# A change to a kernel

A Trainium2 kernel in raw Bass. Each change is traced through the code before it is run; then its result is given, and at the end why.

## The inputs

From the reference program:

~~~python
kernel_name = 'mk_xattn_ffn_d4_seqx_r8_4d8c52'
~~~

The reference program's inputs, by name, type and shape:

~~~text
x: float32 [2, 256, 128]
ctx_1024: float32 [2, 512, 128]
fside_BxS2_0: float32 [2, 512]
L0_xattn_w_out: float32 [128, 128]
L0_xattn_b_out: float32 [128]
L0_ffn_Wg: float32 [128, 8]
L0_ffn_alpha: float32 [8]
L0_ffn_ln_w: float32 [8, 128]
L0_ffn_ln_b: float32 [8, 128]
L0_ffn_fc1_w: float32 [8, 128, 512]
L0_ffn_fc1_b: float32 [8, 512]
L0_ffn_fc2_w: float32 [8, 512, 128]
L0_ffn_fc2_b: float32 [8, 128]
L1_xattn_Wq: float32 [128, 128]
L1_xattn_bq: float32 [128]
L1_xattn_Wk: float32 [128, 128]
L1_xattn_bk: float32 [128]
L1_xattn_Wv: float32 [128, 128]
L1_xattn_bv: float32 [128]
L1_xattn_Wo: float32 [128, 128]
L1_xattn_bo: float32 [128]
L1_ffn_index_b: int32 [256]
L1_ffn_index_t: int32 [256]
L1_ffn_sw1: float32 [64, 128]
L1_ffn_sb1: float32 [64]
L1_ffn_sw2: float32 [64, 128]
L1_ffn_sb2: float32 [64]
L1_ffn_sw3: float32 [128, 64]
L1_ffn_sb3: float32 [128]
L1_ffn_s_ln_g: float32 [64]
L1_ffn_s_ln_b: float32 [64]
L1_ffn_sg_w: float32 [1, 128]
L1_ffn_sg_b: float32 [1]
L1_ffn_eg_w: float32 [8, 128]
L1_ffn_eg_b: float32 [8]
L1_ffn_exp_bias: float32 [8]
L1_ffn_ew1: float32 [8, 64, 128]
L1_ffn_eb1: float32 [8, 64]
L1_ffn_ew2: float32 [8, 64, 128]
L1_ffn_eb2: float32 [8, 64]
L1_ffn_ew3: float32 [8, 128, 64]
L1_ffn_eb3: float32 [8, 128]
L1_ffn_sel_ln_g: float32 [64]
L1_ffn_sel_ln_b: float32 [64]
L2_xattn_Wq: float32 [128, 128]
L2_xattn_Wk: float32 [128, 128]
L2_xattn_Wv: float32 [128, 128]
L2_ffn_clip_x: float32 [1]
L2_ffn_clip_down: float32 [1]
L2_ffn_w_gate: float32 [352, 128]
L2_ffn_w_up: float32 [352, 128]
L2_ffn_w_down: float32 [128, 352]
L3_xattn_Wq: float32 [128, 16, 64]
L3_xattn_bq: float32 [16, 64]
L3_xattn_Wk: float32 [128, 16, 64]
L3_xattn_bk: float32 [16, 64]
L3_xattn_Wv: float32 [128, 16, 64]
L3_xattn_bv: float32 [16, 64]
L3_xattn_Wo: float32 [16, 64, 128]
L3_xattn_bo: float32 [128]
L3_ffn_ln1_w: float32 [128]
L3_ffn_ln2_w: float32 [128]
L3_ffn_wqkv: float32 [192, 128]
L3_ffn_wo: float32 [128, 128]
L3_ffn_gate_w: float32 [8, 128]
L3_ffn_w13: float32 [8, 512, 128]
L3_ffn_w2: float32 [8, 128, 256]
~~~

## The kernel

This version passes the check below. Parts that the changes do not touch are left out, as marked.

~~~python
from contextlib import ExitStack
import numpy as np
import concourse.bass as bass
from concourse import mybir
F32 = mybir.dt.float32
BF16 = mybir.dt.bfloat16
I32 = mybir.dt.int32
U32 = mybir.dt.uint32
ALU = mybir.AluOpType
ACT = mybir.ActivationFunctionType
AX_X = mybir.AxisListType.X
ABSMAX = bass.bass_isa.ReduceOp.absmax
P = 128
NT = 4
T = NT * P
B = 2
SQ = T // B
SK = 512
NK = B * SK
KT = NK // P
H = 16
HD = 8
NPART = 3
PAD = 96
MROW = PAD + 4 * NPART
PROWS = NPART * HD
MAXR = 4 * NPART
ROWS_A = MAXR + NPART * PROWS
VW = 32
# ... lines 30 to 43 left out
CONST = dict(ident=P, mask_n=P, mask_t=P, cos=NT * HD, sin=NT * HD, tokpos=2, eidx=E)
COLS = dict(ln0_w=E, ln0_b=E, fc1_b=E * 4, gcol=5, bq3=8, bk3=8, rms1=1, rms2=1, bq1=1, bk1=1, maskk=KT,
            bsel=5 * NU, fc2_b=P, b9=P)
ROWS = dict(bo0=P, alpha=E, bv1=P, bo1=P, gb=NU, ebias=E, bo3=P,
# ... lines 48 to 53 left out
def columns(widths):
    at, out = 0, {}
    for name, width in widths.items():
        out[name] = (at, at + width)
        at += width
    return out, at
def mega_kernel(nc, d, out_dram):
    ctx = ExitStack()
    with ctx:
        def sb(name, shape, dt=F32):
            return ctx.enter_context(nc.sbuf_tensor(name, shape, dt))
        def sem(name):
            return ctx.enter_context(nc.semaphore(name))
        def pack(name, widths):
            at, width = columns(widths)
            t = sb(name, [P, width])
            return t, {k: t[:, a:b] for k, (a, b) in at.items()}
        const_t, C = pack("const_t", CONST)
        cols_t, CB = pack("cols_t", COLS)
        rows_t, RB = pack("rows_t", ROWS)
# ... lines 74 to 81 stand in the diff
        Vaug = VX[:, 0:4096].rearrange("p (k h w) -> p k h w", k=KT, h=H)
        w12 = VX[:, 4096:4096 + NU * P]
        b12 = VX[:, 5888:5888 + NU * P]
        w3s = VX[:, 5248:5248 + 5 * P].rearrange("p (u n) -> p u n", u=5)
# ... lines 86 to 92 stand in the diff
        Q3 = FC[:, 0:4096].rearrange("p (r t) -> p r t", r=8)
        w13 = FC[:, 0:4096].rearrange("p (e f) -> p e f", e=E)
# ... lines 95 to 108 left out
        V2 = FC[:, 5632:6656].rearrange("p (k n) -> p k n", k=KT)
# ... lines 110 to 119 left out
        K4 = FC[:, 6144:7168].bitcast(BF16).rearrange("p (h t) -> p h t", h=KV3)
        V4 = FC[:, 7168:7680].rearrange("p (t h w) -> p t h w", t=NT, h=KV3)
        ZT = PR[:, 0:5 * T].rearrange("p (r t) -> p r t", r=5)
# ... lines 123 to 130 left out
        scr = sb("scr", [P, 4 * T])
        lnT = scr[:, 0:T]
# ... lines 133 to 143 stand in the diff
        identb = sb("identb", [P, P], BF16)
        maskb = sb("maskb", [P, 2, P], BF16)
        onesel = sb("onesel", [P, 4, P], BF16)
# ... lines 147 to 153 left out
        mp = sb("mp", [P, 2, 2, NPART, 4], BF16)
# ... lines 155 to 167 left out
        combT = sb("combT", [NU, T])
# ... lines 169 to 171 left out
        ps = ctx.enter_context(nc.psum_tensor("ps", [P, 8, 512], F32))
        def bank(b, n=1):
# ... lines 174 to 184 stand in the diff
            ot_turned o_ready onat_turned onatT_ready proj_ready x_ready
            k1_ready k1_read v1_ready v1_read logit_ready comb_ready comb_turned combT_ready hd_ready
# ... lines 187 to 196 left out
        S = {n: sem(n) for n in names}
        s = type("Sems", (), S)
        block = ctx.enter_context(nc.Block())
        tiles = []
        for t in range(NT):
            tiles += [("4", t, KV3), ("r", t, H)]
        lots = []
        lots_till = []
        for n, (_, _, heads) in enumerate(tiles):
# ... lines 206 to 214 left out
        UNIT = [0, 32, 64, 64 + 16]
        TURNS = [0, 1, 2, 3, 4, 5, 7, 9, 10]
        def lot_bank(n):
            return 3 + n % 4
        def groups(a, g):
# ... lines 220 to 228 stand in the diff
            j, done = {nc.gpsimd: (0, s.rep_pool), nc.scalar: (1, s.rep_act), nc.vector: (2, s.rep_dve)}[eng]
            at = {"4": 160 * t + P, "r": 160 * t}[kind]
            eng.wait_ge(s.parts_ready, NPART * (n // 4) + j + 1)
# ... lines 232 to 234 left out
            to = v[:, :, j, :, :] if kind == "r" else v[:, :, :, j, :]
            src = parts[:, j, at:at + heads * HD].rearrange("p (h o c) -> p h o c", h=heads, o=1)\
                .to_broadcast([P, heads, 3, HD])
            i = eng.copy(to, src) if eng is nc.scalar else eng.tensor_copy(to, src)
            i.then_inc(done, 1)
        def spread_and_stack(eng, to_spread, to_stack):
            odd, done = (1, s.stack_act) if eng is nc.scalar else (0, s.stack_dve)
            def stack_lots(tile):
                for n, (tl, h0, nh) in enumerate(lots):
                    if tl == tile and n % 2 == odd:
                        eng.wait_ge(s.rep_turned, n + 1)
                        stack_copy(eng, n, tl, h0, nh).then_inc(done, 1)
# ... lines 247 to 253 left out
        MROW0 = [0, 0, PAD]
# ... lines 255 to 257 left out
        LAG = 2
        PV3 = 4 + LAG
# ... lines 260 to 263 left out
        def pair3(n):
            g, c, qt = n // 4, n // 2 % 2, n % 2
            b, h0 = group_heads(2, g)
            return g, c, qt, h0 // 2 + c, b
# ... lines 268 to 278 left out
        @block.sync
        def _(sp):
# ... lines 281 to 319 stand in the diff
            sp.dma_start(wb_t[:, :], d["w_b"]).then_inc(s.ld_wb, 16)
            sp.dma_start(fc1, d["fc1"]).then_inc(s.ld_fc1, 16)
            sp.dma_start(fc2, d["fc2"]).then_inc(s.ld_fc2, 16)
            sp.dma_start(w12, d["w12"]).then_inc(s.ld_w12, 16)
            sp.dma_start(w3s, d["w3s"]).then_inc(s.ld_w3s, 16)
            sp.dma_start(b12, d["b12"]).then_inc(s.ld_b12, 16)
# ... lines 326 to 334 stand in the diff
            for b in range(B):
                store_queries(1, b)
                load_queries(1, b)
            sp.dma_start(W3, d["w3"]).then_inc(s.ld_w3, 16)
            sp.wait_ge(s.pv3_ready, G)
            sp.dma_start(w13, d["w13"]).then_inc(s.ld_w13, 16)
            sp.dma_start(w2e, d["w2e"]).then_inc(s.ld_w2e, 16)
            sp.wait_ge(s.y_added, 2 * E)
            sp.dma_start(out_dram, x[:, :, :]).then_inc(s.stored, 16)
            sp.wait_ge(s.stored, 16)
        @block.gpsimd
        def _(pool):
            chain = [0]
            def link(ins):
# ... lines 349 to 360 stand in the diff
                pool.tensor_tensor(rstd[:, 0:NT], ve[:, 0:NT], nhalf[:, 0:NT], ALU.pow)\
                    .then_inc(s.rstd_ready, 1)
# ... lines 363 to 371 stand in the diff
            pool.tensor_copy(Vaug[:, :, :, 0:HD], CTXN.rearrange("p k (h c) -> p k h c", h=H))\
# ... lines 373 to 380 stand in the diff
                pool.wait_ge(s.v3_act, 2 * k + 2)
                link(pool.tensor_tensor(V3[:, k, :], V3[:, k, :], RB["bv3"], ALU.add))
                pool.tensor_scalar(V3[:, k, :], V3[:, k, :], CB["maskk"][:, k:k + 1], None, ALU.mult)\
                    .then_inc(s.v3_biased, 1)
            def quantise(dst, src, inv, tmp):
                link(pool.tensor_scalar(tmp, src, inv, ROUND, ALU.mult, ALU.add))
                link(pool.tensor_scalar(tmp, tmp, -ROUND, QMAX, ALU.add, ALU.min))
                return pool.tensor_scalar(dst, tmp, -QMAX - 1.0, None, ALU.max)
# ... lines 389 to 405 left out
            for k in range(3, KT):
                bias_values(k)
            rstd_of(8)
# ... lines 409 to 415 stand in the diff
        @block.scalar
        def _(act):
            def ln_out(k):
                act.wait_ge(s.xn_turned, TURNS.index(k) + 1)
                dst = zT if k == 2 else lnT
                if k in (9, 10):
                    w = CB["rms1"] if k == 9 else CB["rms2"]
                    act.activation(dst[:, :], bank(0), ACT.Copy, scale=w).then_inc(s.lnT_ready, 1)
                else:
                    act.copy(dst[:, :], bank(0)).then_inc(s.lnT_ready, 1)
            def attention(a):
                scale = SCALES[a]
                for step in range(G + 5):
                    g = step - 2
                    n_units = (UNIT[a + 1] - UNIT[a]) // G
                    for part in range(2):
                        if 0 <= g < G:
                            for u in range(part * n_units // 2, (part + 1) * n_units // 2):
                                n = UNIT[a] + g * n_units + u
                                act.wait_ge(s.st_ready, n + 1)
# ... lines 436 to 441 left out
                        if part == 0 and 0 <= step - 1 < G:
                            m = groups(a, step - 1)
# ... lines 444 to 450 stand in the diff
                        m = groups(a, step - 3)
# ... lines 452 to 454 left out
                        act.copy(OT[:, (m % 2) * SQ:(m % 2 + 1) * SQ], bank(7)[:, (m % 2) * SQ:(m % 2 + 1) * SQ])\
# ... lines 456 to 462 left out
            def attention3():
                for n in range(PAIRS3 + LAG):
                    m = n - LAG
                    for half in range(2):
                        if m >= 0:
                            g, c, qt, _, _ = pair3(m)
# ... lines 469 to 471 left out
                            to = PRg[:, g % 2, (2 * c + half) * 1024:(2 * c + half + 1) * 1024]\
                                .rearrange("p (k q) -> p k q", k=4)
                            act.copy(to[:, :, qt * P:(qt + 1) * P],
                                     bank(T_BANKS[half]).rearrange("p (k q) -> p k q", k=4))\
                                .then_inc(s.pt3_ready, 1)
                        if n < PAIRS3:
# ... lines 478 to 481 left out
                            act.activation(P3[:, i % 8, :], bank(S_BANKS[n % 2][half]), ACT.Exp,
# ... lines 483 to 485 left out
                        queries3(n + 2)
# ... lines 487 to 495 stand in the diff
            ln_out(1)
# ... lines 497 to 520 left out
            def values3(n0, n1):
                for n in range(n0, n1):
                    k, half = n // 2, n % 2
                    act.wait_ge(s.v3_ready, n + 1)
                    act.copy(V3[:, k, half * 512:(half + 1) * 512], bank(v3_bank(n))).then_inc(s.v3_act, 1)
# ... lines 526 to 535 left out
            for n in range(4):
                act.wait_ge(s.kv2_ready, n + 1)
                to = KT2[:, n * 512:(n + 1) * 512] if n < 2 else \
                    V2[:, 4 * n - 8:4 * n - 4, :].rearrange("p k n -> p (k n)")
                act.copy(to, bank(6 + n % 2)).then_inc(s.kv2_read, 1)
# ... lines 541 to 551 left out
            act.wait_ge(s.ld_rows, 16)
# ... lines 553 to 563 left out
            for n in range(3):
                act.wait_ge(s.wq_turned, n + 1)
                if n < 2:
                    i = act.copy(wgT[:, n, :, :].rearrange("p c n -> p (c n)"), bankb(1 + n)[:, 0:3 * P])
                else:
                    act.copy(wdT[:, 0:2, :].rearrange("p c n -> p (c n)"), bankb(3)[:, 0:2 * P])
                    i = act.copy(wdT[0:I2R, 2, :], bankb(3)[0:I2R, 2 * P:3 * P])
# ... lines 571 to 573 left out
            act.copy(xqT[:, :], bankb(0)[:, 0:T]).then_inc(s.xqT_ready, 1)
# ... lines 575 to 585 left out
            queries3(0)
# ... lines 587 to 593 stand in the diff
            ln_out(10)
# ... lines 595 to 604 left out
        def _(dve):
# ... lines 606 to 611 left out
            def signal(ins, name):
                told[name] = told.get(name, 0) + 1
                ins.then_inc(S[name], 1)
                dve.wait_ge(S[name], told[name])
# ... lines 616 to 628 left out
            def normalised(k, to=xn):
                src = xn if k == 2 else x
                dve.wait_ge(s.rstd_ready, k + 1)
                if k == 2:
                    dve.wait_ge(s.xn_turned, 2)
# ... lines 634 to 647 left out
            def split_rows(to, src, r, bias, done):
                def less(part):
                    if bias is None:
                        return dve.tensor_tensor(r, src, part, ALU.subtract)
                    return dve.scalar_tensor_tensor(out=r, in0=src, scalar=bias, in1=part, op0=ALU.add,
                                                    op1=ALU.subtract)
                first = dve.tensor_copy(to[:, 0, :], src) if bias is None else \
                    dve.tensor_scalar(to[:, 0, :], src, bias, None, ALU.add)
                signal(first, done)
                link(less(to[:, 0, :]))
                signal(dve.tensor_copy(to[:, 1, :], r), done)
                link(dve.tensor_tensor(r, r, to[:, 1, :], ALU.subtract))
                signal(dve.tensor_copy(to[:, 2, :], r), done)
# ... lines 661 to 684 left out
            def attention(a):
                n_banks = (MAXB[a + 1] - MAXB[a]) // G
                for step in range(G + 4):
                    for part in range(8):
# ... lines 689 to 692 left out
                        if 0 <= g < G:
                            o = bank(2)[:, 256:512].rearrange("p (t c w) -> p t c w", t=2, c=4)
                            b, h0 = group_heads(a, g)
                            to = Onat[:, 2 * b:2 * b + 2, HD * h0:HD * h0 + 4 * HD].rearrange(
# ... lines 697 to 705 left out
                    if step < G:
                        m = mxs[:, step % 2, :, :]
                        to = mp[:, step % 2, :, :, :]
# ... lines 709 to 718 left out
            def attention3():
                def scale_pair(m):
                    dve.wait_ge(s.p3_ready, 2 * m + 2)
                    at = 2 * m % 16
# ... lines 723 to 776 left out
            dve.wait_ge(s.ld_x, 16)
            variances(0)
# ... lines 779 to 787 stand in the diff
            add_row("bo0")
# ... lines 789 to 793 left out
            dve.wait_ge(s.ld_cols, 16)
# ... lines 795 to 828 left out
            def keys1(b):
                dve.wait_ge(s.k1_ready, b + 1)
                dve.wait_ge(S[f"k0_stored{b}"], 16 * NPART)
# ... lines 832 to 860 left out
            for b in range(B):
                dve.wait_ge(S[f"q0_stored{b}"], 16 * (NPART + 2))
# ... lines 863 to 954 left out
            dve.tensor_copy(rest[:, :], bank(1)).then_inc(s.q2_read, 1)
# ... lines 956 to 1008 left out
            dve.tensor_scalar(rest[:, :], bank(6), qs[:, 10:11], None, ALU.mult).then_inc(s.y2_read, 1)
# ... lines 1010 to 1028 left out
            for pair in range(2):
                dve.wait_ge(s.qkv_ready, pair + 1)
                src = bank(1 + pair)[:, 0:384].rearrange("p (t n) -> p t n", t=2)
                for j in range(2):
                    t = 2 * pair + j
                    v = src[:, j, 0:160].rearrange("p (h c) -> p h c", c=HD)
                    a1 = qrope[:, t, :].rearrange("p (h c) -> p h c", c=HD)
                    a2 = qrot[:, t, :].rearrange("p (h c) -> p h c", c=HD)
                    cb = cos4[:, t, :].unsqueeze(1).to_broadcast([P, 20, HD])
                    sb_ = sin4[:, t, :].unsqueeze(1).to_broadcast([P, 20, HD])
# ... lines 1039 to 1041 left out
                    i = dve.tensor_copy(V4[:, t, :, 0:HD],
                                        src[:, j, 160:192].rearrange("p (h c) -> p h c", c=HD))
                link(i)
                q2 = qrope[:, 2 * pair:2 * pair + 2, :]
# ... lines 1046 to 1052 stand in the diff
            project(3, last=False)
            rms_normalise(10)
# ... lines 1055 to 1088 left out
        def _(pe):
            ident = C["ident"]
            def turn_xn(k):
# ... lines 1092 to 1094 left out
                i.then_inc(s.xn_turned, 1)
            def stack(tile_range):
                for n, (tl, h0, nh) in enumerate(lots):
# ... lines 1098 to 1103 left out
                    for h in range(nh):
                        i = pe.transpose(bankb(lot_bank(n))[0:PAD, h * P:(h + 1) * P],
                                         REPv[:, tl % 4, h0 + h, :], identb[:, :])
                    i.then_inc(s.rep_turned, 1)
            def scores_max(a, g, part):
                b, h0 = group_heads(a, g)
                if a < 2 and g in (0, G // 2) and part == 0:
                    pe.wait_ge(S[f"k{a}_loaded{b}"], 16 * NPART)
                    pe.wait_ge(S[f"q{a}_loaded{b}"], 16 * NPART)
                n_banks = (MAXB[a + 1] - MAXB[a]) // G
                for u in range(part * n_banks // 4, (part + 1) * n_banks // 4):
                    n = MAXB[a] + g * n_banks + u
# ... lines 1116 to 1135 stand in the diff
            def scores_exp(a, g, part):
                b, h0 = group_heads(a, g)
                n_units = (UNIT[a + 1] - UNIT[a]) // G
                pe.wait_ge(s.mrow_ready, groups(a, g) + 1)
                for u in range(part * n_units // 4, (part + 1) * n_units // 4):
                    n = UNIT[a] + g * n_units + u
                    if n >= 2:
                        pe.wait_ge(s.p_ready, n - 1)
                    o = bank(3 + 2 * (n % 2), 2)
# ... lines 1145 to 1172 stand in the diff
            def turn_max(a, g):
                n = groups(a, g)
# ... lines 1175 to 1184 left out
            def probs_values(a, g, chunks):
                n = groups(a, g)
# ... lines 1187 to 1193 stand in the diff
                o = bank(7)[:, (n % 2) * SQ:(n % 2 + 1) * SQ]
                if a == 2:
                    for c in range(4 if chunks[0] == 0 else 0):
                        pe.matmul(o[32 * c:32 * c + VW, :], V4[:, 2 * b, h0 // 4, :], pr[:, c * SQ:(c + 1) * SQ],
                                  start=True, stop=False)
                    for c in range(4 if chunks[-1] == 3 else 0):
                        i = pe.matmul(o[32 * c:32 * c + VW, P:SQ], V4[:, 2 * b + 1, h0 // 4, :],
                                      pr[:, 1024 + c * P:1024 + (c + 1) * P], start=False, stop=True)
# ... lines 1202 to 1208 stand in the diff
                    i.then_inc(s.pv_ready, 1)
            def turn_out(a, g):
# ... lines 1211 to 1216 left out
                for t in range(2):
                    i = pe.transpose(bank(2)[:, 256 + t * P:256 + (t + 1) * P],
                                     OT[:, m * SQ + t * P:m * SQ + (t + 1) * P], ident)
# ... lines 1220 to 1238 left out
            def attention3():
                def scores_pair(n):
                    _, _, qt, r, b = pair3(n)
# ... lines 1242 to 1245 left out
                    q0 = b * SQ + qt * P
# ... lines 1247 to 1261 left out
                def values_part(g, part):
                    b, h0 = group_heads(2, g)
                    if part == 0:
                        pe.wait_ge(s.pt3_ready, 8 * (g + 1))
                        pe.wait_ge(s.v3_biased, 4 * (b + 1))
                        pe.wait_ge(s.q3_out, 8)
                        if g >= 2:
                            pe.wait_ge(s.o3_ready, g - 1)
                    pr = PRg[:, g % 2, :]
                    r = part // 2
                    for k in (2 * (part % 2), 2 * (part % 2) + 1):
                        for c in range(2):
                            pv = pe.matmul(bank(O_BANKS[g % 2])[DH3 * c:DH3 * (c + 1), r * SQ:(r + 1) * SQ],
                                           V3[:, 4 * b + k, DH3 * (h0 + 2 * r + c):DH3 * (h0 + 2 * r + c + 1)],
                                           pr[:, (2 * r + c) * 1024 + k * SQ:(2 * r + c) * 1024 + (k + 1) * SQ],
                                           start=(k == 0), stop=(k == 3))
                    if part == 3:
                        pv.then_inc(s.pv3_ready, 1)
                for n in range(PV3 + 4 * G):
                    if n < PAIRS3:
                        scores_pair(n)
                    if n < 6:
# ... lines 1284 to 1290 stand in the diff
                for t in range(NT):
                    i = pe.transpose(bank(0)[:, t * P:(t + 1) * P], Onat[:, t, :], ident)
# ... lines 1293 to 1305 left out
            def values3(n0, n1):
                for n in range(n0, n1):
                    if n >= 3:
                        pe.wait_ge(s.v3_act, n - 2 if n < 14 else n - 1)
# ... lines 1310 to 1320 stand in the diff
            project(0, 0, WA["wo0"])
# ... lines 1322 to 1328 left out
            pe.wait_ge(s.ld_cols, 16)
            pe.wait_ge(s.ld_fc1, 16)
            pe.wait_ge(s.ld_fc2, 16)
# ... lines 1332 to 1339 left out
            def expert_down(e):
# ... lines 1341 to 1343 left out
                for t in range(NT):
                    for c in range(4):
                        i = pe.matmul(bank(4 + e % 2)[:, t * P:(t + 1) * P], actT[:, e % 2, c, t * P:(t + 1) * P],
# ... lines 1347 to 1353 stand in the diff
                pe.matmul(bank(6), WB["wk1"], ctxT[:, b * SK:(b + 1) * SK], start=True, stop=True)\
                    .then_inc(s.k1_ready, 1)
            def values1(b):
                if b:
                    pe.wait_ge(s.v1_read, b)
                else:
                    pe.wait_ge(s.k_split, NPART * 2 * B)
                for k in range(4):
                    i = pe.matmul(bank(6)[:, k * P:(k + 1) * P], ctxT[:, (4 * b + k) * P:(4 * b + k + 1) * P],
# ... lines 1363 to 1365 left out
            for e in range(E):
                if e == 1:
                    pe.wait_ge(s.comb_ready, 1)
                    for t in range(NT):
                        i = pe.transpose(bank(7)[0:E, t * P:(t + 1) * P], comb[:, t, 0:E], ident)
# ... lines 1371 to 1378 left out
            pe.wait_ge(s.combT_ready, 1)
            for t in range(NT):
# ... lines 1381 to 1391 stand in the diff
            turn_xn(4)
# ... lines 1393 to 1539 left out
            pe.wait_ge(s.ld_onesel, 16)
# ... lines 1541 to 1573 left out
def kernel(**inputs):
    import concourse.bacc as bacc
    from concourse.bass_utils import run_bass_kernel_spmd
    from ml_dtypes import bfloat16
    a = {k: np.asarray(v) for k, v in inputs.items()}
    f32 = np.float32
    def pack(widths, parts):
        return np.ascontiguousarray(np.concatenate([np.reshape(parts[k], (P, w)) for k, w in widths.items()], 1))
    def chunks(w):
        return np.moveaxis(w.reshape(*w.shape[:-1], -1, P), -1, 0)
    def row(v):
        return np.broadcast_to(v.reshape(1, -1), (P, v.size))
    def on_top(v):
        return np.concatenate([v, np.zeros((P - v.shape[0], v.shape[1]), v.dtype)], 0)
    i = np.arange(P)
    pos = (np.arange(NT) % 2)[None, :] * P + i[:, None]
    inv_freq = (f32(1.0) / f32(10000.0) ** (np.arange(0, HD, 2, dtype=f32) / f32(HD))).astype(f32)
    angle = pos[:, :, None].astype(f32) * np.concatenate([inv_freq, inv_freq])[None, None, :]
    sign = np.repeat(np.array([-1.0, 1.0], f32), HD // 2)
    const = pack(CONST, dict(
# ... lines 1594 to 1603 stand in the diff
    bsel = np.zeros((P, 5, NU), f32)
    for u in range(NU):
        bsel[H1 * (u % 2):H1 * (u % 2 + 1), u // 2, u] = lb if u < E else a["L1_ffn_s_ln_b"]
    cols = pack(COLS, dict(
        ln0_w=a["L0_ffn_ln_w"].T, ln0_b=a["L0_ffn_ln_b"].T, fc1_b=chunks(a["L0_ffn_fc1_b"]), gcol=gcol,
        bq3=a["L3_xattn_bq"].reshape(8, P).T, bk3=a["L3_xattn_bk"].reshape(8, P).T,
        rms1=a["L3_ffn_ln1_w"], rms2=a["L3_ffn_ln2_w"], bq1=a["L1_xattn_bq"], bk1=a["L1_xattn_bk"], maskk=a["fside_BxS2_0"].reshape(KT, P).T, bsel=bsel,
        fc2_b=on_top(a["L0_ffn_fc2_b"]), b9=on_top(np.concatenate([a["L1_ffn_eb3"], a["L1_ffn_sb3"][None]], 0))))
    rows = pack(ROWS, dict(
        bo0=row(a["L0_xattn_b_out"]), alpha=row(a["L0_ffn_alpha"]), bv1=row(a["L1_xattn_bv"]), bo1=row(a["L1_xattn_bo"]),
        gb=row(np.concatenate([a["L1_ffn_eg_b"], a["L1_ffn_sg_b"]])), ebias=row(a["L1_ffn_exp_bias"]),
        bo3=row(a["L3_xattn_bo"]), clip=row(np.concatenate([a["L2_ffn_clip_x"], a["L2_ffn_clip_down"]])),
        bv3=row(a["L3_xattn_bv"])))
    b1 = np.concatenate([a["L1_ffn_eb1"], a["L1_ffn_sb1"][None]], 0)
    b2 = np.concatenate([a["L1_ffn_eb2"], a["L1_ffn_sb2"][None]], 0)
    w1 = np.concatenate([a["L1_ffn_ew1"], a["L1_ffn_sw1"][None]], 0)
    w2 = np.concatenate([a["L1_ffn_ew2"], a["L1_ffn_sw2"][None]], 0)
    w3 = np.concatenate([a["L1_ffn_ew3"], a["L1_ffn_sw3"][None], np.zeros((1, P, H1), f32)], 0)
# ... lines 1622 to 1628 stand in the diff
        "w_a": pack(W_A, dict(wo0=a["L0_xattn_w_out"].T, wg0=a["L0_ffn_Wg"])),
# ... lines 1630 to 1633 left out
        "w12": np.concatenate([w1, w2], 1).transpose(2, 0, 1).reshape(P, NU * P),
        "b12": row(np.concatenate([b1, b2], 1)),
        "w3s": w3.transpose(0, 2, 1).reshape(5, P, P).transpose(1, 0, 2),
        "w_d": pack(W_D, dict(
            wg1=np.concatenate([a["L1_ffn_eg_w"], a["L1_ffn_sg_w"]], 0).T, wq2=a["L2_xattn_Wq"].T,
            wk2=a["L2_xattn_Wk"].T, wv2=a["L2_xattn_Wv"].T, wqkv=a["L3_ffn_wqkv"].T, wo3f=a["L3_ffn_wo"].T,
            gate3=a["L3_ffn_gate_w"].T, wo3=a["L3_xattn_Wo"].reshape(8, P, P).transpose(1, 0, 2))),
        "w_2": np.concatenate([rows_of_three(a["L2_ffn_w_gate"]).reshape(P, -1),
                               rows_of_three(a["L2_ffn_w_up"]).reshape(P, -1), a["L2_ffn_w_down"]], 1),
        "w3": np.stack([a["L3_xattn_Wq"].reshape(P, -1), a["L3_xattn_Wk"].reshape(P, -1),
# ... lines 1644 to 1646 left out
        "idx": np.broadcast_to(np.stack([a["L1_ffn_index_b"], a["L1_ffn_index_t"]])[None], (P, 2, 256)),
# ... lines 1648 to 1657 left out
~~~

## The check

Each version is built for the chip and then run in the instruction-level simulator with its race detector on. The run must end, and the outputs must be finite and agree with the reference within bounds. A version can fail by a data race, a semaphore race, a deadlock, NaN or inf, wrong values, a read of memory that it has not written, or a refusal by the build. The simulator fills memory that was never written with NaN and refuses most reads of bytes that still belong to an earlier tile.

## Change 1, to the kernel above

~~~diff
--- before.py
+++ after.py
@@ -74,8 +74,8 @@
         wa_t, WA = pack("wa_t", W_A)
         wb_t, WB = pack("wb_t", W_B)
         wd_t, WD = pack("wd_t", W_D)
-        Kst = sb("Kst", [P, H, NK], BF16)
-        Qst = sb("Qst", [P, H, T], BF16)
+        Kst = sb("Kst", [P, B, H, SK], BF16)
+        Qst = sb("Qst", [P, B, H, SQ], BF16)
         REP = sb("REP", [P, 4 * H * PAD], BF16)
         REPv = REP[:, :].rearrange("p (t h r) -> p t h r", t=4, h=H)
         VX = sb("VX", [P, 8192])
@@ -86,7 +86,7 @@
         K3 = VX[:, :].rearrange("p (r k) -> p r k", r=8)
         Kparts = REP[:, 0:NPART * NK].rearrange("p (i k) -> p i k", i=NPART)
         Qparts = REP[:, NPART * NK:NPART * (NK + T)].rearrange("p (i t) -> p i t", i=NPART)
-        V3 = Kst[:, :, :].rearrange("p h k -> p (h k)").bitcast(F32).rearrange("p (k n) -> p k n", k=KT)
+        V3 = Kst[:, :, :, :].rearrange("p b h k -> p (b h k)").bitcast(F32).rearrange("p (k n) -> p k n", k=KT)
         FC = sb("FC", [P, 8192])
         fc1 = FC[:, 0:4096].rearrange("p (e f) -> p e f", e=E)
         fc2 = FC[:, 4096:8192].rearrange("p (e c n) -> p e c n", e=E, c=4)
@@ -133,11 +133,11 @@
         zT = scr[:, T:2 * T]
         Onat = scr[:, 2 * T:3 * T].rearrange("p (t n) -> p t n", t=NT)
         OT = scr[:, 3 * T:4 * T]
-        P3 = Qst[:, :, :].rearrange("p h t -> p (h t)").bitcast(F32).rearrange("p (s k) -> p s k", s=8)
+        P3 = Qst[:, :, :, :].rearrange("p b h t -> p (b h t)").bitcast(F32).rearrange("p (s k) -> p s k", s=8)
         OT3b = [OT3, scr[:, :].rearrange("p (r q) -> p r q", r=8)]
         parts = sb("parts", [P, NPART, 640], BF16)
-        Kscr = nc.dram_tensor("k_rows", (PROWS, H, NK), BF16).ap()
-        Qscr = nc.dram_tensor("q_rows", (PROWS + 2 * HD, H, T), BF16).ap()
+        Kscr = nc.dram_tensor("k_rows", (B, PROWS, H, SK), BF16).ap()
+        Qscr = nc.dram_tensor("q_rows", (B, PROWS + 2 * HD, H, SQ), BF16).ap()
         rest = sb("rest", [P, T])
         ctxT = sb("ctxT", [P, NK])
         CTXN = PR[:, 0:1024].rearrange("p (k n) -> p k n", k=KT)
@@ -174,11 +174,11 @@
             return ps[:, b:b + n, :].rearrange("p b n -> p (b n)")
         def bankb(b):
             return ps[:, b, :].bitcast(BF16)
-        names = """ld_const ld_x ld_ctxT ld_ctx ld_cols ld_rows ld_sel ld_onesel ld_wa ld_wb ld_fc1 ld_fc2
+        names = """ld_const ld_x ld_ctxT ld_ctxT1 ld_ctx ld_cols ld_rows ld_sel ld_onesel ld_zero0 ld_zero1 ld_wa ld_wb ld_fc1 ld_fc2
             ld_w12 ld_w3s ld_b12 ld_w2 ld_wd ld_w3 ld_idx ld_w13 ld_w2e
             dve_done pool_done setup_dve setup_pool
             masks_ready k_split q_split k0_stored0 k0_stored1 q0_stored0 q0_stored1 k1_stored0 k1_stored1 q1_stored0 q1_stored1
-            k0_loaded0 k0_loaded1 q0_loaded0 q0_loaded1 k1_loaded0 k1_loaded1 q1_loaded0 q1_loaded1 rows_zero
+            k0_loaded0 k0_loaded1 q0_loaded0 q0_loaded1 k1_loaded0 k1_loaded1 q1_loaded0 q1_loaded1
             parts_ready rep_dve rep_act rep_pool rep_turned stack_dve stack_act
             var_ready rstd_ready xn_ready xn_turned lnT_ready
             smax_ready smax_read m_ready m_turned mrow_ready st_ready p_ready pv_ready ot_ready
@@ -220,9 +220,9 @@
             return a * G + g
         def stack_copy(eng, n, tl, h0, nh):
             kind, t, _ = tiles[tl]
-            dst = {"r": Qst, "4": K4}[kind]
             src = bankb(lot_bank(n))[0:PAD, 0:nh * P].rearrange("p (h t) -> p h t", h=nh)
-            to = dst[0:PAD, h0:h0 + nh, t * P:(t + 1) * P]
+            to = K4[0:PAD, h0:h0 + nh, t * P:(t + 1) * P] if kind == "4" else \
+                Qst[0:PAD, t // 2, h0:h0 + nh, (t % 2) * P:(t % 2 + 1) * P]
             return eng.tensor_copy(to, src) if eng is nc.vector else eng.copy(to, src)
         def spread(eng, n):
             kind, t, heads = tiles[n]
@@ -281,39 +281,38 @@
             def store_keys(phase, b):
                 for i in range(NPART):
                     sp.wait_ge(s.k_split, NPART * (2 * phase + b) + i + 1)
-                    sp.dma_start(Kscr[HD * i:HD * (i + 1), :, b * SK:(b + 1) * SK].rearrange("c h k -> h c k"),
+                    sp.dma_start(Kscr[b, HD * i:HD * (i + 1), :, :].rearrange("c h k -> h c k"),
                                  Kparts[:, i, b * SK:(b + 1) * SK]).then_inc(S[f"k{phase}_stored{b}"], 16)
             def load_keys(phase, b):
                 sp.wait_ge(S[f"k{phase}_stored{b}"], 16 * NPART)
                 for a in range(NPART):
-                    sp.dma_start(Kst[MAXR + PROWS * a:MAXR + PROWS * (a + 1), :, b * SK:(b + 1) * SK],
-                                 Kscr[:, :, b * SK:(b + 1) * SK]).then_inc(S[f"k{phase}_loaded{b}"], 16)
+                    sp.dma_start(Kst[MAXR + PROWS * a:MAXR + PROWS * (a + 1), b, :, :], Kscr[b, :, :, :]).then_inc(S[f"k{phase}_loaded{b}"], 16)
             def store_queries(phase, b):
                 for i in range(NPART):
                     sp.wait_ge(s.q_split, NPART * (2 * phase + b) + i + 1)
                     for at in ((i, i + NPART) if i < 2 else (i,)):
-                        sp.dma_start(Qscr[HD * at:HD * (at + 1), :, b * SQ:(b + 1) * SQ].rearrange("c h k -> h c k"),
+                        sp.dma_start(Qscr[b, HD * at:HD * (at + 1), :, :].rearrange("c h k -> h c k"),
                                      Qparts[:, i, b * SQ:(b + 1) * SQ]).then_inc(S[f"q{phase}_stored{b}"], 16)
             def load_queries(phase, b):
                 sp.wait_ge(S[f"q{phase}_stored{b}"], 16 * (NPART + 2))
                 for a in range(NPART):
-                    sp.dma_start(Qst[MAXR + PROWS * a:MAXR + PROWS * (a + 1), :, b * SQ:(b + 1) * SQ],
-                                 Qscr[HD * a:HD * a + PROWS, :, b * SQ:(b + 1) * SQ])\
+                    sp.dma_start(Qst[MAXR + PROWS * a:MAXR + PROWS * (a + 1), b, :, :],
+                                 Qscr[b, HD * a:HD * a + PROWS, :, :])\
                         .then_inc(S[f"q{phase}_loaded{b}"], 16)
             sp.dma_start(x[:, :, :], d["x"]).then_inc(s.ld_x, 16)
-            sp.dma_start(ctxT[:, :], d["ctxT"]).then_inc(s.ld_ctxT, 16)
+            sp.dma_start(ctxT[:, 0:SK], d["ctxT"][:, 0:SK]).then_inc(s.ld_ctxT, 16)
             sp.dma_start(const_t[:, :], d["const"]).then_inc(s.ld_const, 16)
-            sp.dma_start(Kst[0:MAXR, :, :], d["sel"]).then_inc(s.ld_sel, 16)
-            sp.dma_start(CTXN, d["ctx"]).then_inc(s.ld_ctx, 16)
+            sp.dma_start(ctxT[:, SK:NK], d["ctxT"][:, SK:NK]).then_inc(s.ld_ctxT1, 16)
+            sp.dma_start(Kst[0:MAXR, :, :, :], d["sel"]).then_inc(s.ld_sel, 16)
+            sp.dma_start(Qst[0:MAXR, :, :, :], d["zeros"]).then_inc(s.ld_zero0, 16)
             store_keys(0, 0)
-            store_keys(0, 1)
             load_keys(0, 0)
             store_queries(0, 0)
             load_queries(0, 0)
+            store_keys(0, 1)
             load_keys(0, 1)
             store_queries(0, 1)
             load_queries(0, 1)
-            sp.dma_start(rows_t[:, :], d["rows"]).then_inc(s.ld_rows, 16)
             sp.dma_start(onesel[:, :, :], d["onesel"]).then_inc(s.ld_onesel, 16)
             sp.dma_start(wa_t[:, :], d["w_a"]).then_inc(s.ld_wa, 16)
             sp.dma_start(cols_t[:, :], d["cols"]).then_inc(s.ld_cols, 16)
@@ -326,9 +325,10 @@
             sp.dma_start(wd_t[:, :], d["w_d"]).then_inc(s.ld_wd, 16)
             sp.wait_ge(s.pv_ready, G)
             sp.dma_start(idx, d["idx"]).then_inc(s.ld_idx, 16)
+            sp.wait_ge(s.st_ready, UNIT[1])
+            sp.dma_start(Qst[0:MAXR, :, :, :], d["zeros"]).then_inc(s.ld_zero1, 16)
             for b in range(B):
                 store_keys(1, b)
-            for b in range(B):
                 load_keys(1, b)
             sp.wait_ge(s.y_ready, E + 1)
             sp.dma_start(w2_t, d["w_2"]).then_inc(s.ld_w2, 16)
@@ -349,12 +349,9 @@
                 chain[0] += 1
                 ins.then_inc(s.pool_done, 1)
                 pool.wait_ge(s.pool_done, chain[0])
-            def clear_max_rows():
-                pool.memset(Qst[0:MAXR, :, :].rearrange("p h t -> p (h t)").bitcast(F32), 0.0)\
-                    .then_inc(s.rows_zero, 1)
             pool.memset(nhalf[:, :], -0.5).then_inc(s.setup_pool, 1)
-            clear_max_rows()
-            pool.wait_ge(s.setup_pool, 1)
+            pool.memset(Vaug[:, :, :, HD:HD + 1], 1.0).then_inc(s.setup_pool, 1)
+            pool.wait_ge(s.setup_pool, 2)
             def rstd_of(k):
                 pool.wait_ge(s.var_ready, k + 1)
                 link(pool.tensor_scalar(ve[:, 0:NT], mv[:, :, 1], EPS, None, ALU.add))
@@ -363,9 +360,6 @@
             rstd_of(0)
             pool.wait_ge(s.ld_const, 16)
             pool.tensor_copy(identb[:, :], C["ident"]).then_inc(s.masks_ready, 1)
-            pool.memset(VX[:, 0:4096], 0.0).then_inc(s.setup_pool, 1)
-            pool.wait_ge(s.setup_pool, 2)
-            pool.memset(Vaug[:, :, :, HD:HD + 1], 1.0).then_inc(s.setup_pool, 1)
             pool.tensor_copy(maskb[:, 0, :], C["mask_n"]).then_inc(s.masks_ready, 1)
             pool.tensor_copy(maskb[:, 1, :], C["mask_t"]).then_inc(s.masks_ready, 1)
             pool.wait_ge(s.ld_ctx, 16)
@@ -373,8 +367,6 @@
                 .then_inc(s.setup_pool, 1)
             rstd_of(1)
             rstd_of(2)
-            pool.wait_ge(s.st_ready, UNIT[1])
-            clear_max_rows()
             rstd_of(3)
             rstd_of(4)
             def bias_values(k):
@@ -409,7 +401,7 @@
             rstd_of(9)
             pool.wait_ge(s.proj_ready, 3)
             pool.memset(REP[:, :].bitcast(F32), 0.0).then_inc(s.setup_pool, 1)
-            pool.wait_ge(s.setup_pool, 5)
+            pool.wait_ge(s.setup_pool, 4)
             for n in ROPE_TILES:
                 spread(pool, n)
             rstd_of(10)
@@ -444,7 +436,7 @@
                             gg = step - 1
                             act.wait_ge(s.m_turned, m + 1)
                             b, h0 = group_heads(a, gg)
-                            act.copy(Qst[MROW0[a]:MROW0[a] + MAXR, h0:h0 + 4, b * SQ:(b + 1) * SQ],
+                            act.copy(Qst[MROW0[a]:MROW0[a] + MAXR, b, h0:h0 + 4, :],
                                      bankb(2)[0:MAXR, 0:SQ].unsqueeze(1).to_broadcast([MAXR, 4, SQ]))\
                                .then_inc(s.mrow_ready, 1)
                     if 0 <= step - 3 < G:
@@ -487,9 +479,12 @@
             def onat_out(n):
                 act.wait_ge(s.onat_turned, n + 1)
                 act.copy(OT[:, :], bank(0)).then_inc(s.onatT_ready, 1)
+            act.wait_ge(s.ld_ctxT, 16)
+            act.dma_start(rows_t[:, :], d["rows"]).then_inc(s.ld_rows, 16)
+            act.dma_start(CTXN, d["ctx"]).then_inc(s.ld_ctx, 16)
             act.wait_ge(s.setup_dve, 1)
             warm(ACT.Exp)
-            act.wait_ge(s.setup_pool, 4)
+            act.wait_ge(s.setup_pool, 3)
             attention(0)
             onat_out(0)
             act.wait_ge(s.ld_cols, 16)
@@ -587,7 +582,7 @@
             queries3(1)
             attention3()
             ln_out(9)
-            act.wait_ge(s.setup_pool, 5)
+            act.wait_ge(s.setup_pool, 4)
             spread_and_stack(act, ROPE_TILES, ROPE_TILES)
             attention(2)
             onat_out(2)
@@ -779,9 +774,11 @@
             dve.wait_ge(s.ld_ctxT, 16)
             split_rows(Kparts[:, :, 0:SK], ctxT[:, 0:SK], rest[:, 0:SK], None, 'k_split')
             normalised(0)
-            split_rows(Kparts[:, :, SK:NK], ctxT[:, SK:NK], rest[:, 0:SK], None, 'k_split')
-            dve.wait_ge(s.xn_turned, 1)
             for b in range(B):
+                if b:
+                    dve.wait_ge(s.ld_ctxT1, 16)
+                    split_rows(Kparts[:, :, SK:NK], ctxT[:, SK:NK], rest[:, 0:SK], None, 'k_split')
+                dve.wait_ge(s.xn_turned, 1)
                 split_rows(Qparts[:, :, b * SQ:(b + 1) * SQ], bank(0)[:, b * SQ:(b + 1) * SQ], rest[:, 0:SQ], None,
                            'q_split')
             dve.wait_ge(s.ld_rows, 16)
@@ -1046,7 +1043,7 @@
                 link(dve.tensor_tensor(q2, q2, qrot[:, 2 * pair:2 * pair + 2, :], ALU.add))
                 split(q2.rearrange("p t n -> p (t n)"), 320 * pair, 320)
                 if pair == 0:
-                    dve.wait_ge(s.setup_pool, 5)
+                    dve.wait_ge(s.setup_pool, 4)
                     spread_and_stack(dve, ROPE_TILES[0:4], [])
             spread_and_stack(dve, ROPE_TILES[4:8], ROPE_TILES)
             attention(2)
@@ -1116,20 +1113,20 @@
                     if n >= 2:
                         pe.wait_ge(s.smax_read, n - 1)
                     if a < 2:
-                        q0, h = b * SQ + (u // 4) * P, h0 + u % 4
-                        i = pe.matmul(bank(n % 2), Qst[0:ROWS_A, h, q0:q0 + P], Kst[0:ROWS_A, h, b * SK:(b + 1) * SK],
+                        q0, h = (u // 4) * P, h0 + u % 4
+                        i = pe.matmul(bank(n % 2), Qst[0:ROWS_A, b, h, q0:q0 + P], Kst[0:ROWS_A, b, h, :],
                                       start=True, stop=True)
                     elif u == 0:
                         for c in range(4):
                             o = bank(n % 2)[:, c * P:(c + 1) * P]
-                            pe.matmul(o, Qst[0:PAD, h0 + c, b * SQ:b * SQ + P], K4[0:PAD, h0 // 4, b * SQ:b * SQ + P],
+                            pe.matmul(o, Qst[0:PAD, b, h0 + c, 0:P], K4[0:PAD, h0 // 4, b * SQ:b * SQ + P],
                                       start=True, stop=False)
                             i = pe.matmul(o, identb[:, :], maskb[:, 0, :], start=False, stop=True)
                     else:
                         for c in range(2):
                             h = h0 + 2 * (u - 1) + c
                             o = bank(n % 2)[:, c * SQ:(c + 1) * SQ]
-                            pe.matmul(o, Qst[0:PAD, h, b * SQ + P:(b + 1) * SQ], K4[0:PAD, h0 // 4, b * SQ:(b + 1) * SQ],
+                            pe.matmul(o, Qst[0:PAD, b, h, P:SQ], K4[0:PAD, h0 // 4, b * SQ:(b + 1) * SQ],
                                       start=True, stop=False)
                             i = pe.matmul(o[:, P:SQ], identb[:, :], maskb[:, 0, :], start=False, stop=True)
                     i.then_inc(s.smax_ready, 1)
@@ -1145,28 +1142,28 @@
                     if a < 2:
                         h = h0 + u
                         for k in range(4):
-                            k0 = b * SK + k * P
+                            k0 = k * P
                             ok = o[:, k * SQ:(k + 1) * SQ]
-                            i = pe.matmul(ok, Kst[0:ROWS_A, h, k0:k0 + P], Qst[0:ROWS_A, h, b * SQ:(b + 1) * SQ],
+                            i = pe.matmul(ok, Kst[0:ROWS_A, b, h, k0:k0 + P], Qst[0:ROWS_A, b, h, :],
                                           start=True, stop=True)
                     elif u == 0:
                         for c in range(0, 4, 2):
                             ok = o[:, c * SQ:(c + 2) * SQ].rearrange("p (c q) -> p c q", c=2)
                             pe.matmul(ok, K4[0:PAD, h0 // 4, b * SQ:b * SQ + P],
-                                      Qst[0:PAD, h0 + c:h0 + c + 2, b * SQ:(b + 1) * SQ], start=True, stop=False)
+                                      Qst[0:PAD, b, h0 + c:h0 + c + 2, :], start=True, stop=False)
                             for j in range(2):
                                 pe.matmul(ok[:, j, :], onesel[0:MROW, c + j, :],
-                                          Qst[0:MROW, h0 + c + j, b * SQ:(b + 1) * SQ], start=False, stop=False)
+                                          Qst[0:MROW, b, h0 + c + j, :], start=False, stop=False)
                             i = pe.matmul(ok[:, :, 0:P], identb[:, :],
                                           maskb[:, 1, :].unsqueeze(1).to_broadcast([P, 2, P]),
                                           start=False, stop=True)
                     else:
                         ok = o[:, 0:512].rearrange("p (c q) -> p c q", c=4)
                         pe.matmul(ok, K4[0:PAD, h0 // 4, b * SQ + P:(b + 1) * SQ],
-                                  Qst[0:PAD, h0:h0 + 4, b * SQ + P:(b + 1) * SQ], start=True, stop=False)
+                                  Qst[0:PAD, b, h0:h0 + 4, P:SQ], start=True, stop=False)
                         for j in range(4):
                             pe.matmul(ok[:, j, :], onesel[0:MROW, j, :],
-                                      Qst[0:MROW, h0 + j, b * SQ + P:(b + 1) * SQ], start=False, stop=False)
+                                      Qst[0:MROW, b, h0 + j, P:SQ], start=False, stop=False)
                         i = pe.matmul(ok, identb[:, :], maskb[:, 1, :].unsqueeze(1).to_broadcast([P, 4, P]),
                                       start=False, stop=True)
                     i.then_inc(s.st_ready, 1)
@@ -1187,7 +1184,7 @@
                 b, h0 = group_heads(a, g)
                 pe.wait_ge(s.p_ready, UNIT[a] + (g + 1) * ((UNIT[a + 1] - UNIT[a]) // G))
                 if n == 0:
-                    pe.wait_ge(s.setup_pool, 4)
+                    pe.wait_ge(s.setup_pool, 3)
                 pr = PRg[:, g % 2, :]
                 if n >= 1 and chunks[0] == 0:
                     pe.wait_ge(s.ot_ready, n)
@@ -1202,7 +1199,7 @@
                 else:
                     for k in chunks:
                         for c in range(4):
-                            i = pe.matmul(o[32 * c:32 * c + VW, :], Vaug[:, 4 * b + k, h0 + c, :],
+                            i = pe.matmul(o[32 * c:32 * c + HD + 1, :], Vaug[:, 4 * b + k, h0 + c, 0:HD + 1],
                                           pr[:, c * 1024 + k * SQ:c * 1024 + (k + 1) * SQ],
                                           start=(k == 0), stop=(k == 3))
                 if chunks[-1] == 3:
@@ -1284,7 +1281,8 @@
                         queries3(n + 2)
                     if 0 <= n - LAG < PAIRS3:
                         turn_pair(n - LAG)
-                    if n >= PV3:
+                    if n >= PV3 and (n - PV3) % 2:
+                        values_part(*divmod(n - PV3 - 1, 4))
                         values_part(*divmod(n - PV3, 4))
             def project(n, a, w):
                 pe.wait_ge(s.o_ready, (a + 1) * G)
@@ -1310,11 +1308,16 @@
                     pe.matmul(bank(v3_bank(n)), ctxT[:, (n // 2) * P:(n // 2 + 1) * P],
                               W3[:, 2, (n % 2) * 512:(n % 2 + 1) * 512], start=True, stop=True)\
                         .then_inc(s.v3_ready, 1)
+            def keep_busy(n, b):
+                for _ in range(n):
+                    pe.matmul(bank(b), ident, ctxT[:, 0:SK], start=True, stop=True)
             pe.wait_ge(s.ld_const, 16)
+            pe.wait_ge(s.ld_ctxT, 16)
             turn_xn(0)
+            keep_busy(5, 7)
             pe.wait_ge(s.q_split, B * NPART)
             pe.wait_ge(s.ld_sel, 16)
-            pe.wait_ge(s.rows_zero, 1)
+            pe.wait_ge(s.ld_zero0, 16)
             pe.wait_ge(s.masks_ready, 1)
             attention(0)
             pe.wait_ge(s.ld_wa, 16)
@@ -1347,7 +1350,7 @@
                                       fc2[:, e, c, :], start=(c == 0), stop=(c == 3))
                 i.then_inc(s.y_ready, 1)
             pe.wait_ge(s.ld_wb, 16)
-            pe.wait_ge(s.ld_ctxT, 16)
+            pe.wait_ge(s.ld_ctxT1, 16)
             def keys1(b):
                 if b:
                     pe.wait_ge(s.k_split, NPART * (B + 1))
@@ -1381,11 +1384,13 @@
                 i = pe.matmul(bank(3)[:, t * P:(t + 1) * P], combT[0:E, t * P:(t + 1) * P],
                               CB["fc2_b"][0:E, :], start=True, stop=True)
             i.then_inc(s.y_ready, 1)
+            keep_busy(4, 7)
             turn_xn(3)
             pe.wait_ge(s.lnT_ready, 3)
             pe.matmul(bank(2), WB["wq1"], lnT[:, :], start=True, stop=True).then_inc(s.q2_ready, 1)
+            keep_busy(6, 7)
             pe.wait_ge(s.q_split, 2 * B * NPART)
-            pe.wait_ge(s.rows_zero, 2)
+            pe.wait_ge(s.ld_zero1, 16)
             pe.wait_ge(s.v1_read, B)
             attention(1)
             project(1, 1, WB["wo1"])
@@ -1594,10 +1599,10 @@
         ident=np.eye(P, dtype=f32), mask_n=np.where(i[None, :] > i[:, None], f32(NEG), f32(0)),
         mask_t=np.where(i[:, None] > i[None, :], f32(NEG), f32(0)), cos=np.cos(angle), sin=np.sin(angle) * sign,
         tokpos=np.stack([i, i + P], 1).astype(f32), eidx=row(np.arange(E, dtype=f32))))
-    sel = np.zeros((4 * NPART, H, NK), bfloat16)
+    sel = np.zeros((4 * NPART, B, H, SK), bfloat16)
     onesel = np.zeros((P, 4, P), bfloat16)
     for c in range(4):
-        sel[c::4, c::4] = 1
+        sel[c::4, :, c::4] = 1
         onesel[PAD + c:MROW:4, c] = 1
     g, lb = a["L1_ffn_sel_ln_g"], a["L1_ffn_sel_ln_b"]
     gcol = np.stack([np.concatenate([g, g])] * 4 + [np.concatenate([a["L1_ffn_s_ln_g"], np.ones(H1, f32)])], 1)
@@ -1622,7 +1627,7 @@
     def rows_of_three(w):
         return np.concatenate([w, np.ones((3 * P - I2, P), f32)], 0).reshape(3, P, P).transpose(1, 0, 2)
     arrays = {
-        "const": const, "cols": cols, "rows": rows, "sel": sel, "onesel": onesel,
+        "zeros": np.zeros((4 * NPART, B, H, SQ), bfloat16), "const": const, "cols": cols, "rows": rows, "sel": sel, "onesel": onesel,
         "x": a["x"].reshape(NT, P, P).transpose(1, 0, 2),
         "ctx": a["ctx_1024"].reshape(KT, P, P).transpose(1, 0, 2),
         "ctxT": a["ctx_1024"].reshape(NK, P).T,
~~~

### Trace

1. The hunks, in order.
 - Kst and Qst gain a leading B axis; V3 and P3 are re-viewed; Kscr and Qscr become batch-major.
 - Names: `ld_ctxT1`, `ld_zero0` and `ld_zero1` added, `rows_zero` removed.
 - `stack_copy` indexes Qst by `t // 2` and `t % 2`.
 - SP: ctxT in two halves, zeros DMAs into Qst[0:12], new store/load order; rows and ctx leave SP, ctx and rows now issued by ACT.
 - Pool: `clear_max_rows` and the VX memset go, ones memset moves up, setup_pool waits renumbered.
 - ACT: mrow copy index, two DMAs, waits 3 and 4. DVE: K split of b=1 moves into the loop, wait 4.
 - PE: score indices, Vaug read 9 wide, `values_part` in pairs, `keep_busy` on bank 7, new load waits.
 - Host: `sel` 4-D, `zeros` added.

2. Layout. Kst per partition is 2·16·512 bf16 = 16384 elements; V3 as fp32 is 8192 = 8·1024. Qst is 8192 bf16 = 4096 fp32 = 8 slots of 512. Sizes are unchanged. `Kst[0:ROWS_A, b, h, k0:k0+P]` with k0 = k·P matches the old column b·512+k·128. `(u // 4) * P` covers queries 0..127 and 128..255 of batch b. For a=2, `Qst[0:PAD, b, h0 + c:h0 + c + 2, :]` is [96, 2, 256], matching `ok`. stack_copy at t=0 gives b 0, columns 0..127; t=2 gives b 1, columns 0..127; t=3 gives b 1, columns 128..255. Correct.

3. DRAM rows. `Kscr[b, 8i:8i+8]` takes i=0..2, 24 rows. `Qscr[b, 8a:8a+24]` at a=2 ends at 40 = PROWS+2·HD. Load destinations [24, 16, 512] and [24, 16, 256] match their sources. `sel[c::4, :, c::4]` sets heads on axis 2 of (12, B, H, SK), as before. `zeros` is (12, B, H, SQ) bf16, matching Qst[0:12]. The binding of host arrays to `d` is left out, so nothing is concluded about it.

4. Could phase 1 stores overwrite rows that are still being loaded? SP waits `pv_ready, G` first; PE had waited k0_loaded{b} at 16·3 and q0_loaded{b} before its scores. store_keys(1,1) and load_keys(1,0) touch different b. DVE needs k1_ready and k0_stored{b} for keys1, and k_split 7..12 needs no phase 1 load, so the alternating order makes no cycle.

5. Start-up order. DVE: K split b0 (k_split 1..3), normalised(0), xn_turned 1, Q split b0 (q_split 1..3), ld_ctxT1, K split b1 (4..6), Q split b1 (4..6). SP asks for k 1..3, q 1..3, k 4..6, q 4..6. Same order. ld_ctxT1 is issued before any SP wait. `rest` is shared: each split ends in `signal`, which waits on its own increment, so its reader has finished before reuse. PE waits q_split 6 before attention(0) can rewrite bank 0.

6. Who clears the max rows? Trip one: SP issues zeros with ld_zero0; PE waits 16 before attention(0). ACT's mrow copy comes after m_turned, itself after those PE scores, so the DMA write precedes it. Trip two: SP waits st_ready 32. scores_exp waits mrow_ready for each group, so all layer 0 mrow writes are finished, and the Trainium skill's TensorE page says that matmuls complete in program order, so earlier score reads are done. PE waits ld_zero1 before attention(1). Each DMA has its own semaphore. Closed on both sides.

7. setup_pool counts: nhalf 1, ones 2, Vaug copy 3, REP memset 4. Printed waits: pool 2, ACT and PE 3, then pool, ACT and DVE 4. Consistent. Ones at column 8 and copies at columns 0..7 do not overlap. masks_ready: the identb copy and maskb copy now stand with no wait between them, and PE waits 1. Can the second increment come first? Each Q7 core goes through Pool instructions in turn and completion needs all eight, so the second cannot complete before the first.

8. CTXN lives in PR. ACT issues that DMA, pool waits ld_ctx 16 and copies (count 3), and ACT waits 3 before attention(0) can fill PR. The rows load keeps its DVE and ACT waits on ld_rows. A DMA issued from ACT is legal.

9. VX is no longer zeroed. Are Vaug columns 9..31 read? `Vaug[:, 4 * b + k, h0 + c, 0:HD + 1]` reads 9 columns only, all written. The output is partitions 32c..32c+8, starting on a quadrant. But `act.copy(OT[...], bank(7)[...])` reads all 128 partitions, and rows 32c+9..32c+31 are written by no value matmul. Is that an unwritten read?

10. `keep_busy(5, 7)` runs before attention(0): `pe.matmul(bank(7), ident, ctxT[:, 0:SK], ...)` writes 128 partitions by 512 columns with finite ctxT. Later `start=True` matmuls clear bits in their quadrant, not data, per the Trainium skill's PSUM page. Rows 9..31 therefore hold finite ctxT, ordered before ACT by pv_ready. The transpose of OT places them in columns w = 9..31, where finite junk harms nothing unless used; denominators are at w = 8. Layer 1 finds the same or fresh keep_busy data. Layer 3 still writes all VW columns.

11. keep_busy's own hazards. ident is waited by ld_const, ctxT[:, 0:512] by ld_ctxT just before. ctxT is still an operand in values3, so it is intact in layer 1. Bank 7 at `keep_busy(4, 7)`: the comb transpose's reader is fenced by combT_ready 1, waited above. Attention(0)'s bank 7 copies feed o_ready, which project waited. Bank 6 holds k1/v1, not 7. The hidden banks of the experts are in left-out lines. The next bank 7 readers follow pv_ready.

12. ctxT second half on PE: `ld_ctxT1` is waited before keys1, with ld_ctxT waited earlier. Both halves are covered.

13. values_part pairs. PV3 = 6, n up to 37. n=7 issues (0,0),(0,1); n=9 issues (0,2),(0,3); n=21 issues (3,2),(3,3); n=37 issues (7,2),(7,3). All 32 parts, in order. Does the delay starve ACT? Part 3 of g is at n = 4g+9 as before, so pv3_ready comes at the same step. Part 0 waits pt3_ready 8(g+1), met by turns up to pair 4g+3 at n = 4g+5. No cycle.

14. Pool without the st_ready wait: rstd_of(3) still waits var_ready 4, given by DVE much later, so rstd is not overwritten early.

15. Weighing. No fault follows from the printed lines. The riskiest new access is ACT's full-height read of bank 7 after the 9-row matmuls; `keep_busy(5, 7)` writes those rows first. The remaining doubt lies in left-out lines: a bank 7 use in the experts and the host binding of `zeros`. The forecast is a pass.

Verdict before the run: it passes the check (chance of passing: 88 in 100).

### Result

The version passed the check. It also gave the right result on a Trainium2 chip.

## Why change 1 passed

A near version failed with a data race:

~~~text
PsumBankConflict: PSUM bank conflict (core 0): DVE READ(ps) and the earlier PE WRITE(ps) both use PSUM bank 5, partitions 0-31, and nothing orders them: the earlier instruction is PE instruction #563 and engine DVE is only synchronized with PE instructions through #555.
Prior Instruction I-3974 :  PE Matmult out=[dt.float32@ps_set+2560:[[4096, 128], [1, 512]]] in=[dt.float32@ctxT_set:[[1024, 128], [1, 512]], dt.float32@const_t_set:[[458, 128], [1, 128]]] start_tensor_calc=True stop_tensor_calc=True tile_size=(128, 128) tile_position=(0, 0) 
[cut]
~~~

From that version to this one:

~~~diff
--- before.py
+++ after.py
@@ -1385,9 +1385,9 @@
                               CB["fc2_b"][0:E, :], start=True, stop=True)
             i.then_inc(s.y_ready, 1)
-            keep_busy(4, 5)
+            keep_busy(4, 7)
             turn_xn(3)
             pe.wait_ge(s.lnT_ready, 3)
             pe.matmul(bank(2), WB["wq1"], lnT[:, :], start=True, stop=True).then_inc(s.q2_ready, 1)
-            keep_busy(6, 5)
+            keep_busy(6, 7)
             pe.wait_ge(s.q_split, 2 * B * NPART)
             pe.wait_ge(s.ld_zero1, 16)
~~~

The place most easily broken is the PSUM bank that the filler matmuls of `keep_busy` write. `keep_busy` itself waits for no reader, so an earlier wait on PE must already cover every read of that bank by another engine.

The near version had `keep_busy(4, 5)` and `keep_busy(6, 5)`. Its message names a PE write at `ps_set+2560`, which is 5·512, bank 5, with `ctxT` and `const_t` as inputs: a filler matmul. DVE was synchronized with PE only through #555, while the write is #563. `expert_down` puts odd experts in `bank(4 + e % 2)`, so the DVE read is likely the last odd expert's output; the message does not name it. No wait printed between the last expert work and the filler holds PE for that read.

This version uses bank 7. Its last printed use there before the filler is the transpose of `comb`, and `pe.wait_ge(s.combT_ready, 1)` stands before `keep_busy(4, 7)`. The copy behind that semaphore is left out, but the name and the pass agree. Later bank 7 writers are on PE, and the reader in attention(1) follows `pv_ready`.

The deciding rule is in the message and the Trainium skill's PSUM page: two engines on one bank and quadrant must be ordered. The chip run was also right; the near version on a chip is not run.

The trace in hindsight. The forecast was right. Step 11 decided it: it tied bank 7 to `combT_ready` before `keep_busy(4, 7)`. Step 10 adds why the filler before attention(0) is needed: it writes the rows that 9-row value matmuls leave alone.

Recounted: st_ready 32 is `UNIT[1]`; setup_pool reaches 4; n=37 issues parts (7,2) and (7,3).

Step 11 rested on left-out lines for the bank 7 readers behind `combT_ready` and `o_ready`, and for the experts' hidden banks; step 3 left the binding of `zeros` open. The pass settles the binding, and shows no conflict on bank 7. Step 11 did not consider bank 5, which `bank(4 + e % 2)` makes the dangerous choice.

To carry over. When filler matmuls are added to keep TensorE busy, list the last reader on another engine of the bank they write, and find the PE wait on that reader that stands before the filler.
